# A change to a kernel

A Trainium2 kernel in raw Bass. Each change is traced through the code before it is run; then its result is given, and at the end why.

## The inputs

From the reference program:

~~~python
kernel_name = 'mk_xattn_ffn_d1_seqx_r4_418a57'
~~~

The reference program's inputs, by name, type and shape:

~~~text
x: float32 [16, 256, 512]
ctx_2048: float32 [16, 256, 512]
L0_ffn_w_gate: float32 [2048, 512]
L0_ffn_w_up: float32 [2048, 512]
L0_ffn_w_down: float32 [512, 2048]
~~~

## The kernel

This version passes the check below. Parts that the changes do not touch are left out, as marked.

~~~python
from collections import namedtuple
from contextlib import ExitStack
import concourse.bass as bass
from concourse import mybir
F32 = mybir.dt.float32
F32R = mybir.dt.float32r
BF16 = mybir.dt.bfloat16
F16 = mybir.dt.float16
ALU = mybir.AluOpType
ACT = mybir.ActivationFunctionType
AX = mybir.AxisListType
P = 128
HEADS, HD = 16, 32
EPS = 1e-5
# ... lines 15 to 18 left out
T_PAIR = 4
H_PAIR = 2 * HEADS
FILLS = H_PAIR // 4
LAG_T, LAG_V = 1, 3
PT, PT_LATER = 3, 4
# ... lines 24 to 30 stand in the diff
USES = FILLS + T_PAIR
Step = namedtuple("Step", "heads batches y_tiles fed")
FIRST = Step(range(HEADS, H_PAIR), 2, (2, 3), ())
SECOND = Step(range(H_PAIR), 2, (0, 1, 2, 3), (2, 3))
MIDDLE = Step(range(H_PAIR), 2, (0, 1, 2, 3), (0, 1, 2, 3))
LAST_HEADS = Step(range(HEADS), 0, (0, 1), (0, 1, 2, 3))
# ... lines 37 to 46 left out
Tail = namedtuple("Tail", "moments norm turned split")
TAIL = Tail({(22, 0): 0, (34, 1): 1},
            {(30, 1): 0, (32, 1): 1, (35, 0): 2, (35, 1): 3}, {(31, 0): 0, (33, 0): 1, (36, 0): 2, (36, 1): 3},
            {(36, 2): 0, (37, 0): 1, (37, 1): 2, (37, 2): 3})
TAIL_SECOND = TAIL._replace(norm={(30, 1): 0, (32, 1): 1, (35, 0): 2, (35, 1): 3},
# ... lines 52 to 63 stand in the diff
    if step is SECOND:
        return SECOND_INPUT_STATS, SECOND_INPUT_MOMENTS, SECOND_INPUT_NORM
    return INPUT_STATS, INPUT_MOMENTS, INPUT_NORM
W_BUFFERS = 5
# ... lines 68 to 73 left out
def ticks_of(step):
    if step is FIRST:
        return range(HEADS, H_PAIR + OVERLAP)
    return range(OVERLAP if step is SECOND else 0, TICKS)
def feed_forward_order(h_tiles, groups, kd, tiles):
    per, steps = h_tiles // groups, 3 * kd
    piece = steps // len(tiles)
# ... lines 81 to 83 left out
    for j in range(h_tiles):
        order += [("gate", j, 0, c) for c in range(steps)]
        for n, tile in enumerate(tiles):
# ... lines 87 to 89 left out
    assert per == 2 and len(tiles) in (2, 4)
    together = [(n, c) for n in range(3) for c in range(3)]
    together += [(0, 3), (0, 4), (1, 3), (1, 4), (2, 3), (0, 5), (2, 4), (1, 5), (2, 5)]
    order += [("down", groups - 1, tiles[n], c) for n, c in together if n < len(tiles)]
    for tile in tiles[3:]:
        order += down(groups - 1, tile)
    return order
def build(nc, x, ctx, gu_w, dn_w, out):
    batches, seq, dim = x.shape
    h_tiles = gu_w.shape[0]
    kd = dim // P
    groups = dn_w.shape[0]
    per = h_tiles // groups
    pairs = batches // 2
    assert seq == 2 * P and dim == HEADS * HD == 4 * P and batches % 2 == 0 and per == 2
# ... lines 105 to 111 stand in the diff
    for tiles, order in orders.items():
        ends[tiles] = {}
        for n, (kind, a, b, c) in enumerate(order):
            if c == (3 * kd if kind != "down" else 3 * per) - 1:
                ends[tiles].setdefault(part_of(tiles, n), []).append((kind, a, b))
# ... lines 117 to 121 left out
    with ExitStack() as stack:
# ... lines 123 to 129 left out
        dn_hi = sb("dn_hi", [P, h_tiles, dim], F32R)
        raw = sb("raw", [P, 2, 2 * kd * P])
        gu_raw, dn_raw = raw[:, 0], raw[:, 1].rearrange("p (t d) -> p t d", t=per)
        gu_lo = sb("gu_lo", [P, GU_LO, 2, kd, P], F32R)
        dn_lo = sb("dn_lo", [P, DN_LO, per, dim], F32R)
        gu_lo_dram = nc.dram_tensor("gu_lo_dram", (h_tiles, P, 2 * kd * P), F32, kind="Internal").ap()
        dn_lo_dram = nc.dram_tensor("dn_lo_dram", (groups, P, per, dim), F32, kind="Internal").ap()
# ... lines 137 to 141 left out
        x_pairs = sb("x_pairs", [P, 2, T_PAIR, dim])
        x_in = sb("x_in", [P, 2, dim])
        ctx_in = sb("ctx_in", [P, 2, dim])
        split = sb("split", [P, 4, 2 * P], F32R)
        stacks = sb("stacks", [P, 2, 4, 2, 2 * P], F32R)
        v_parts = sb("v_parts", [P, 2, HEADS, 3, VP], BF16)
# ... lines 148 to 150 left out
        v_rest = sb("v_rest", [P, 2, HEADS // 2, HD])
        heads_out = sb("heads_out", [P, 2, 2, 4, VP])
        quotient = sb("quotient", [P, 2, 2, 4])
        y_in = sb("y_in", [P, dim])
        neg_max = sb("neg_max", [P, 3, 2])
        in_stats, y_stats = sb("in_stats", [P, 2, 2, 6]), sb("y_stats", [P, 2, 4, 6])
        in_moments, y_moments = sb("in_moments", [P, 2, 2]), sb("y_moments", [P, T_PAIR, 2])
        in_var, y_var = sb("in_var", [P, 2]), sb("y_var", [P, T_PAIR])
        in_rstd, y_rstd = sb("in_rstd", [P, 2]), sb("y_rstd", [P, T_PAIR])
        minus_half = sb("minus_half", [P, 2])
        mask = sb("mask", [P, 2 * P])
        ident = sb("ident", [P, P])
        gate_ps, up_ps = ps("gate_ps"), ps("up_ps")
        down_ps = [ps("down_ps0"), ps("down_ps1")]
        score_ps, pt_ps, pv_ps, turn_ps = ps("score_ps"), ps("pt_ps"), ps("pv_ps"), ps("turn_ps")
        y_ps = (turn_ps, score_ps, pt_ps, pv_ps)
        first_y_ps = (None, None, score_ps, turn_ps)
        first_score_ps = (gate_ps, up_ps, *down_ps)
# ... lines 169 to 183 left out
        masked, p_lo_done, pv_reduced = sem("masked"), sem("p_lo_done"), sem("pv_reduced")
        pt_done = sem("pt_done")
        quotient_done, heads_scaled, x_att_added = sem("quotient_done"), sem("heads_scaled"), sem("x_att_added")
        in_stats_done, in_moments_done, in_var_done, in_normed = (
            sem("in_stats_done"), sem("in_moments_done"), sem("in_var_done"), sem("in_normed"))
        y_stats_done, y_moments_done, y_var_done, y_normed = (
            sem("y_stats_done"), sem("y_moments_done"), sem("y_var_done"), sem("y_normed"))
# ... lines 191 to 195 left out
        w_hi_done = [sem("w_hi_by_act_done"), sem("w_hi_by_pool_done")]
# ... lines 197 to 202 left out
        def heads(i, t):
            return H_PAIR * i + t - HEADS
        first_dma = 2 * H_PAIR - HEADS
# ... lines 206 to 210 left out
        def in_pairs(step):
            return not on_pe(step)
        def values_at(t, step):
            if step is FIRST:
                return [h for h in step.heads if t == min(h + LAG_V, H_PAIR + 1)]
            if not in_pairs(step):
                return [t - LAG_V] if t - LAG_V in step.heads else []
            return [h for h in (t - LAG_V - 1, t - LAG_V) if t % 2 == 0 and h in step.heads]
        def on_pe(step):
            return step in (FIRST, SECOND)
        def turned_at(t, step):
            if step is FIRST:
                return [h for h in step.heads if t == min(h + 2, H_PAIR)]
            return [t - LAG_T] if t - LAG_T in step.heads else []
        def pt_bank(n):
            return score_ps if n < HEADS and n % 2 == 1 else pt_ps
        def probs_of(n):
            if n < HEADS:
                return y_in[:, 0:3 * P] if n % 3 == 2 else probs[:, n % 3]
            return probs[:, (n + 1) % 2]
        def probs_left_by(n):
            return n - 3 if n <= HEADS else n - 2
        def turns(n):
            return 16 * ((n - first_dma) // PT_LATER + 1)
        def fills(i, g):
            return FILLS * i + g - FILLS // 2
        def stack_count(i, g):
            return STACK_INC * (FILLS // 2 * (i - 1) + g // 2 + g % 2)
        def direct(i, g):
            return i == 0 or (i, g) == (1, 0)
# ... lines 241 to 244 left out
        def split_into(i, g):
            if direct(i, g):
# ... lines 247 to 250 left out
        def x_loaded(n, tile):
            if n == 1:
                return w_buffers[-1].rearrange("p (t d) -> p t d", t=2)[:, tile]
            if n == 2:
                return y_in[:].rearrange("p (a d) -> p a d", a=2) if tile == 0 else h_full[:, :, 0:2 * P]
            if n == 3:
                return p_parts_room()[:, tile]
            return x_in[:, tile]
        def p_parts_room():
            room = p_parts[:].rearrange("p a b n -> p (a b n)").bitcast(F32)
            return room[:, 0:2 * dim].rearrange("p (t d) -> p t d", t=2)
        def x_ready(n):
            return {0: (x_in_loaded, 16), 1: (x_next_loaded, 16), 2: (x_early_loaded, 32), 3: (x_early_loaded, 48)}.get(
# ... lines 264 to 272 left out
        def ctx_half(n, half):
            return ctx_of(n).rearrange("p t (h d) -> p t h d", h=HEADS)[:, :, 8 * half:8 * half + 8, :]
# ... lines 275 to 278 left out
        def sums(i, k, tile, step):
            before = 0 if isinstance(i, int) and i == 1 else groups * (T_PAIR * (i - 1) - T_PAIR // 2)
            return before + len(step.fed) * k + tile - step.fed[0]
        def adds(i, k, tile, step):
            if len(step.fed) == 2:
                before = 0 if i == 1 else 2 + groups * T_PAIR * (pairs - 1)
                return before + tile - step.fed[0]
            return 2 + groups * T_PAIR * (i - 2) + T_PAIR * k + tile
        def row(array, i):
            if isinstance(i, int):
                return array[i]
# ... lines 290 to 295 stand in the diff
            g = fill_at(t, step)
            return None if g is None or direct(i, g) else g
        def y_split_at(t, part, step):
            tile = tail(step).split.get((t, part))
            return tile if tile in step.y_tiles else None
        def down_bank(a, tile, step):
            n = tile - step.fed[0]
            if a == groups - 1 and n >= 2:
                return (up_ps, down_ps[0])[n - 2]
            return down_ps[n % 2]
        def gates_ended(t, part, step):
            before = (t, part - 1) if part else (t - 1, 2)
            return [a for kind, a, _ in ends[step.fed].get(before, []) if kind == "gate"]
        def y_buffer(step, tile):
            if tile % 2 == 0:
                return y_in[:]
            return h_full[:, 1] if step is FIRST else v_rest[:].rearrange("p t h d -> p (t h d)")
        def y_bank(tile, step):
            return (first_y_ps if step is FIRST else y_ps)[tile]
        def attended(i):
            return x_pairs[:, i % 2]
        def fed_x(i):
            return x_pairs[:, (i - 1) % 2]
        def columns(step):
            return slice(P * step.fed[0], P * (step.fed[-1] + 1))
        pieces = h_tiles + groups
        w_buffers = [gu_raw] + [
            b.rearrange("p t d -> p (t d)") for b in (dn_raw, attended(1)[:, 0:2], attended(1)[:, 2:4], h_full[:], attended(0)[:, 0:2])]
# ... lines 324 to 329 left out
        def rounded_by(owner, count=None):
            return sum(owner_of(n) == owner for n in range(pieces if count is None else count))
        def hi_rounded(n):
            return w_hi_done[owner_of(n)], rounded_by(owner_of(n), n + 1)
        def pieces_at(t):
            return [n for n in range(EARLY_PIECES, pieces) if t == FIRST.heads[0] + 2 * (n - EARLY_PIECES) // 3]
# ... lines 336 to 372 left out
        def add_heads(engine, i, g):
            n = fills(i, g)
# ... lines 375 to 378 left out
            engine.tensor_tensor(values, values, quotient[:, n % 2].unsqueeze(3).broadcast_to([P, 2, 4, HD]), ALU.mult
# ... lines 380 to 382 left out
            xs = attended(i)[:, 2 * (g // 4):2 * (g // 4) + 2, (g % 4) * P:(g % 4 + 1) * P].rearrange(
                "p q (h d) -> p q h d", h=4)
            engine.tensor_tensor(xs, xs, values, ALU.add).then_inc(x_att_added, 1)
        @block.sync
        def _(sp):
            def load_batch(i, b):
                n = batch(i, b)
                if not none(n):
                    sp.wait_ge(turned, fills(i, 4 * b))
# ... lines 392 to 397 left out
            def load_x_2():
                sp.wait_ge(y_turned, tokens(0, T_PAIR - 1) + 1)
                for tile in range(2):
                    source = x_batch[2][:, tile]
                    if tile == 1:
                        source = source.rearrange("p (a d) -> p a d", a=2)
                    sp.dma_start(y_in[:] if tile == 0 else x_loaded(2, 1), source).then_inc(x_early_loaded, 16)
            def load_x_3():
                sp.wait_ge(in_normed, 6)
# ... lines 407 to 410 left out
            def load_piece(n):
                if n == pieces - 1:
                    sp.wait_ge(in_normed, 4)
                elif n >= W_BUFFERS:
# ... lines 415 to 420 left out
            def fill_stack(i, g):
                sp.wait_ge(turn_lo_done, fills(i, g) + 1)
                sp.sem_inc(sp_passed, 1)
                if not none(fills(i, g - 1)):
                    sp.wait_ge(scores_done, heads(i, 4 * (g - 1)))
                fill_from(sp, i, g, 0)
            def load_gu(j):
                buffer, loaded, _ = raw_gu(j)
                sp.dma_start(buffer, gu_w[j].rearrange("p u k n -> p (u k n)")).then_inc(loaded, 16)
            def load_dn(k):
                sp.dma_start(dn_raw, dn_w[k]).then_inc(dn_loaded, 16)
            def keep_gu_lo(j):
                sp.wait_ge(gu_lo_done, j + 1)
                sp.dma_start(gu_lo_dram[j], flat(gu_lo_of(1, j).bitcast(F32))).then_inc(gu_lo_stored[gu_room(j)], 16)
# ... lines 435 to 437 left out
            def load_gu_lo(n):
# ... lines 439 to 447 left out
                elif n >= GU_LO:
# ... lines 449 to 455 left out
            def load_dn_lo(n):
# ... lines 457 to 459 left out
                if n == 0:
                    sp.wait_ge(dn_lo_stored, 16 * groups)
                    sp.sem_inc(sp_passed, 1)
                    sp.wait_ge(down_done, groups * len(SECOND.fed))
                elif n >= DN_LO:
                    before = (i, k - DN_LO) if k >= DN_LO else (i - 1, k - DN_LO + groups)
                    step = MIDDLE if before[0] <= pairs else LAST
                    sp.wait_ge(down_done, sums(*before, step.fed[-1], step) + 1)
                b, _ = dn_lo_use(i, k)
                sp.dma_start(dn_lo[:, b].bitcast(F32), dn_lo_dram[k]).then_inc(dn_lo_loaded[b], 16)
            def load_x(i, step):
# ... lines 471 to 473 left out
                tiles = slice(step.y_tiles[0], step.y_tiles[-1] + 1)
                if len(step.y_tiles) == 2:
                    source = x_batch[0 if step is FIRST else batches - 1]
                else:
                    source = row(x_pair, i - 1)
                sp.dma_start(attended(i)[:, tiles], source).then_inc(x_att_loaded, 16)
# ... lines 480 to 483 left out
                sp.dma_start_transpose(pt_of(n), p_parts[:, n % PT].rearrange("p a n -> p (a n)")
                                       ).then_inc(pt_loaded[n % PT_LATER], 16)
            def attention(i, t, step):
                if t == 3 and step not in (FIRST, LAST):
# ... lines 488 to 495 stand in the diff
                    load_x_3()
                if t == 24 and step.batches == 2 and step is not FIRST:
                    load_batch(i, 2)
                if filled_at(i, t - 1, step) is not None:
                    fill_stack(i, filled_at(i, t - 1, step))
                if filled_at(i, t - 2, step) is not None:
                    fill_from(sp, i, filled_at(i, t - 2, step), 1)
                    if step is SECOND:
                        fill_from(sp, i, filled_at(i, t - 2, step), 2)
            def feed_forward(i, t, step):
                for part in range(3):
                    for kind, a, b in ends[step.fed].get((t, part), []):
                        if kind == "up" and step is SECOND:
# ... lines 509 to 513 left out
                        if kind == "up" and step is not SECOND:
                            load_gu_lo(h_tiles * (i - 2) + a + GU_LO)
                        if kind == "down" and b == step.fed[-1] and step is SECOND:
# ... lines 517 to 523 left out
                        if kind == "down" and b == step.fed[-1] and step is not SECOND:
                            load_dn_lo(groups * (i - 2) + a + DN_LO)
            def keep_made(t):
                made = [2] if t == ticks_of(SECOND)[0] + 2 else []
                for part in range(3):
                    made += [a + 3 for kind, a, _ in ends[SECOND.fed].get((t - 2, part), []) if kind == "up"]
                for j in made:
                    if j < h_tiles:
                        keep_gu_lo(j)
                    if j + 2 < h_tiles:
                        load_gu(j + 2)
            def store(i, step):
                if len(step.fed) == 2:
                    target = out_batch[0 if step is SECOND else batches - 1]
                else:
                    target = row(out_pair, i - 2)
                for tile in step.fed:
                    sp.wait_ge(down_free, 2 + adds(i, groups - 1, tile, step) + 1)
                    sp.sem_inc(sp_passed, 1)
                    sp.dma_start(target[:, tile - step.fed[0], :], fed_x(i)[:, tile, :]).then_inc(out_stored, 16)
                if step is LAST:
                    sp.wait_ge(out_stored, 16 * (tokens(i - 1, step.fed[-1]) + 1))
# ... lines 546 to 550 left out
            load_x(0, FIRST)
            for t in ticks_of(FIRST):
                attention(0, t, FIRST)
                for n in range(EARLY_PIECES) if t == FIRST.heads[0] else pieces_at(t - 1):
                    if n + W_BUFFERS < pieces:
                        load_piece(n + W_BUFFERS)
                if t == PIECES_READ:
                    for owner in range(2):
# ... lines 559 to 567 stand in the diff
                for t in ticks_of(step):
                    attention(i, t, step)
                    if step is SECOND:
                        keep_made(t)
# ... lines 572 to 574 left out
            run(1, SECOND)
            for i in range(2, pairs):
                run(i, MIDDLE)
            run(pairs, LAST_HEADS)
# ... lines 579 to 588 stand in the diff
                    n = batch(i, g // 4)
                    pe.wait_ge(ctx_next_loaded if n == 1 else ctx_loaded, loads(n))
                if fills(i, g):
                    pe.wait_ge(turn_lo_done, fills(i, g))
# ... lines 593 to 595 left out
                    pe.wait_ge(y_lo_done, tokens(0, 3) + 1)
                c = (g % 4) * P
                for n in range(2):
                    for tile in range(2):
# ... lines 600 to 613 stand in the diff
                                           start=n == 0, stop=n == 2)
                            if tile == 1 and n == 2:
                                mm.then_inc(scores_done, 1)
            def scores(i, t):
                pe.wait_ge(stack_loaded[t // 4 % 2][t % 4], stack_count(i, t // 4))
                pe.wait_ge(masked, 2 * heads(i, t))
                if t == 0 and i > 1:
                    pe.wait_ge(y_lo_done, tokens(i - 1, 1) + 1)
                if (i, t) == (1, 4):
                    pe.wait_ge(y_lo_done, tokens(0, 2) + 1)
                s = stacks[0:3 * HD, t // 4 % 2, t % 4]
                for tile in range(2):
                    mm = pe.matmul(score_ps[:, tile * 2 * P:(tile + 1) * 2 * P],
                                   s[:, 0, tile * P:(tile + 1) * P], s[:, 1, :], start=True, stop=True)
                mm.then_inc(scores_done, 1)
            def turn_probs(i, t):
                n = heads(i, t)
                pe.wait_ge(exp_done, 2 * n + 2)
                if n > HEADS:
                    pe.wait_ge(p_lo_done, n)
                elif n >= 2:
                    pe.wait_ge(p_lo_done, n - 1)
                for k in range(3):
                    mm = pe.transpose(pt_bank(n)[:, k * P:(k + 1) * P], probs_of(n)[:, k * P:(k + 1) * P], ident[:])
                mm.then_inc(pt_done, 1)
            def values(i, t, room):
# ... lines 640 to 649 left out
                for tile, blocks in enumerate((((0, 0),), ((1, 0), (2, 1)))):
                    for n, (b, keys) in enumerate(blocks):
                        for part in range(2):
                            mm = pe.matmul(pv_ps[:, (2 * room + tile) * 3 * VP:(2 * room + tile + 1) * 3 * VP],
                                           pt_of(n_head)[:, 3 * part + b],
                                           v_parts[:, keys, t % HEADS].rearrange("p a v -> p (a v)"),
                                           start=(n == 0 and part == 0),
                                           stop=(n == len(blocks) - 1 and part == 1))
                mm.then_inc(pv_done, 1)
# ... lines 659 to 665 stand in the diff
                if tile == 0:
                    pe.wait_ge(turn_lo_done, fills(i, 3 if step is LAST_HEADS else FILLS) + 1)
                for k in range(kd):
                    mm = pe.transpose(y_bank(tile, step)[:, k * P:(k + 1) * P],
                                      y_buffer(step, tile)[:, k * P:(k + 1) * P], ident[:])
                mm.then_inc(y_turned, 1)
            def product(i, n, step):
                kind, a, b, c = orders[step.fed][n]
                if kind == "down":
                    first = b == step.fed[0]
                    hh, term = divmod(c, 3)
                    term = (0, 2, 1)[term]
                    if c == 0:
                        if a == groups - 1 and b - step.fed[0] == 2:
                            pe.wait_ge(up_free, h_tiles * (i - 1) + h_tiles + 1)
                        else:
                            behind = {(groups - 1, 3): 3, (0, 0): 1}.get((a, b - step.fed[0]), 2)
                            if a == 0 or len(step.fed) == T_PAIR:
# ... lines 684 to 694 left out
                    mm = pe.matmul(down_bank(a, b, step)[:], (h_lo if term == 1 else h_hi)[:, hh, b * P:(b + 1) * P],
                                   dn_lo[:, dn_lo_buffer(i, a), hh] if term == 2 else dn_hi[:, per * a + hh],
                                   start=(c == 0 and (a == 0 or len(step.fed) == T_PAIR)),
                                   stop=(c == 3 * per - 1 and (a == groups - 1 or len(step.fed) == T_PAIR)))
# ... lines 699 to 702 left out
                k, term = divmod(c, 3)
                if c == 0:
                    pe.wait_ge((gate_free, up_free)[u], h_tiles * (i - 1) + a + 1)
                if c == 0 and u == 1 and a == 0:
                    pe.wait_ge(down_free, adds(i, 0, step.fed[0], step) + 1)
# ... lines 708 to 712 left out
                        pe.wait_ge(gu_lo_loaded[buffer], count)
                mm = pe.matmul((gate_ps, up_ps)[u][:, columns(step)],
                               gu_lo_of(i, a)[:, u, k] if term == 2 else gu_hi[:, a, u, k],
                               (yt_lo if term == 1 else yt_hi)[:, k, columns(step)], start=(c == 0), stop=(c == 3 * kd - 1))
# ... lines 717 to 727 stand in the diff
                    for h in turned_at(t, step):
                        turn_probs(i, h)
                if part == 1:
                    for room, h in enumerate(values_at(t, step)):
# ... lines 732 to 745 stand in the diff
                        if part_of(step.fed, n) == (t, part):
                            product(i, n, step)
            def run(i, step):
                for t in ticks_of(step):
                    for part in range(3):
                        at(i, t, part, step)
                        if step is FIRST and t >= H_PAIR:
                            at(1, t - H_PAIR, part, SECOND)
            pe.wait_ge(consts_ready, 2)
            for n in range(WARM_FIRST):
# ... lines 756 to 764 stand in the diff
            run(pairs, LAST_HEADS)
            run(pairs + 1, LAST)
        @block.vector
        def _(dve):
            def stats_counted(n):
                return 2 * n + 2 + (1 if n >= 2 else 0)
            def input_stats(i, b, tile):
# ... lines 772 to 774 left out
                if (n, tile) == (2, 1):
                    for half in range(2):
                        dve.bn_stats(in_stats[:, tile, half], x_loaded(n, tile)[:, half]).then_inc(in_stats_done, 1)
                    return
                source = y_in[:] if (n, tile) == (2, 0) else x_loaded(n, tile)
                dve.bn_stats(in_stats[:, tile, 0], source).then_inc(in_stats_done, 1)
            def input_moments(i, b):
                n = batch(i, b)
                dve.wait_ge(in_stats_done, stats_counted(n))
                dve.sem_inc(dve_passed, 1)
                for tile in range(2):
                    parts = 2 if (n, tile) == (2, 1) else 1
# ... lines 787 to 793 stand in the diff
                if n in (1, 2, 3):
                    dve.wait_ge(turned, fills(i, 4 * b))
                for tile in range(2):
# ... lines 797 to 802 stand in the diff
                dve.wait_ge(x_att_added, fills(i, g) + 1)
                for n in range(2):
                    dve.bn_stats(y_stats[:, n, g % 4, :], attended(i)[:, 2 * (g // 4) + n, (g % 4) * P:(g % 4 + 1) * P]
                                 ).then_inc(y_stats_done, 1)
            def y_moments_of(i, half):
                dve.wait_ge(y_stats_done, 2 * fills(i, 4 * half + 4))
                dve.sem_inc(dve_passed, 1)
                for tile in range(2):
                    dve.bn_aggr(y_moments[:, 2 * half + tile, :],
                                y_stats[:, tile].rearrange("p c s -> p (c s)")).then_inc(y_moments_done, 1)
                dve.wait_ge(y_moments_done, tokens(i, 2 * half) + 2)
                var = y_moments[:, 2 * half:2 * half + 2, 1]
                dve.scalar_tensor_tensor(out=y_var[:, 2 * half:2 * half + 2], in0=var, scalar=EPS, in1=var,
                                         op0=ALU.add, op1=ALU.max).then_inc(y_var_done, 1)
            def y_norm(i, tile, step):
                if tile % 2 == 0:
                    dve.wait_ge(y_rstd_done, batch(i, tile // 2) + 1)
                elif step is FIRST:
                    for owner in range(2):
                        dve.wait_ge(w_hi_done[owner], rounded_by(owner))
                if tile >= 2 and tile - 2 in step.y_tiles:
# ... lines 824 to 829 stand in the diff
                dve.wait_ge(scores_done, heads(i, t) + 1)
                n = probs_left_by(heads(i, t))
                if n >= first_dma:
                    dve.wait_ge(p_lo_done, n + 1)
                elif n >= 0:
                    dve.wait_ge(pt_done, n + 1)
                dve.sem_inc(dve_passed, 1)
                scored = first_score_ps[t % 4] if direct(i, t // 4) else score_ps
                for tile, (lo, hi, m) in enumerate(((0, P, P), (P, 3 * P, 0))):
                    dve.tensor_tensor_reduce(probs_of(heads(i, t))[:, lo:hi], scored[:, tile * 2 * P:tile * 2 * P + hi - lo],
                                             mask[:, m:], -SCALE, -NEG, ALU.add, ALU.min,
                                             neg_max[:, heads(i, t) % 3, tile:tile + 1]).then_inc(masked, 1)
            def split_qk_lo(i, g):
                dve.wait_ge(turn_hi_done, fills(i, g) + 1)
                parts = split_into(i, g)
                dve.tensor_tensor(parts[:, 1:4:2, :], turn_ps[:].rearrange("p (a n) -> p a n", a=2),
                                  parts[:, 0:4:2, :].bitcast(F32), ALU.subtract).then_inc(turn_lo_done, 1)
            def split_y_lo(i, tile, step):
                dve.wait_ge(y_hi_done, tokens(i, tile) + 1)
                cols = slice(tile * P, (tile + 1) * P)
                dve.tensor_tensor(yt_lo[:, :, cols], y_bank(tile, step)[:].rearrange("p (k n) -> p k n", k=kd),
                                  yt_hi[:, :, cols].bitcast(F32), ALU.subtract).then_inc(y_lo_done, 1)
            def split_probs_lo(i, t):
                dve.wait_ge(p_hi_done, heads(i, t) + 1)
                n = heads(i, t)
                if n < first_dma:
                    dve.scalar_tensor_tensor(out=pt_of(n)[:, 3:6].rearrange("p a n -> p (a n)"), in0=pt_bank(n)[:, 0:3 * P],
                                             scalar=P_SCALE, in1=pt_of(n)[:, 0:3].rearrange("p a n -> p (a n)"),
                                             op0=ALU.mult, op1=ALU.subtract).then_inc(p_lo_done, 1)
                    return
                dve.scalar_tensor_tensor(out=p_parts[:, heads(i, t) % PT, 1, :], in0=probs_of(n), scalar=P_SCALE,
                                         in1=p_parts[:, heads(i, t) % PT, 0, :], op0=ALU.mult, op1=ALU.subtract
                                         ).then_inc(p_lo_done, 1)
            def collect_heads(i, hs, step):
                t = hs[-1]
                dve.wait_ge(pv_done, heads(i, t) + 1)
                n = fills(i, t // 4)
# ... lines 867 to 869 left out
                dve.tensor_reduce(heads_out[:, n % 2, :, hs[0] % 4:hs[0] % 4 + k, :].rearrange("p q h v -> p h q v"),
                                  pv_ps[:, 0:6 * VP * k].rearrange("p (h q a v) -> p h q v a", h=k, q=2, a=3),
                                  AX.X, ALU.add).then_inc(pv_reduced, k)
# ... lines 873 to 880 left out
            def gated(i, j, step):
# ... lines 882 to 884 left out
                dve.scalar_tensor_tensor(out=hf, in0=hf, scalar=1.0, in1=gate_ps[:, columns(step)], op0=ALU.add, op1=ALU.mult
                                         ).then_inc(gate_free, 1)
            def hidden(i, j, step):
# ... lines 888 to 891 left out
                dve.scalar_tensor_tensor(out=hf, in0=hf, scalar=0.5, in1=up_ps[:, columns(step)], op0=ALU.mult, op1=ALU.mult
                                         ).then_inc(up_free, 1)
            def split_h_lo(i, j, step):
                dve.wait_ge(h_hi_done, h_tiles * (i - 1) + j + 1)
                dve.tensor_tensor(h_lo[:, j % per, columns(step)], h_full[:, j % 2, columns(step)],
                                  h_hi[:, j % per, columns(step)].bitcast(F32), ALU.subtract).then_inc(h_lo_done, 1)
            def add_down(i, k, tile, step):
                if k < groups - 1 and len(step.fed) == 2:
                    return
                dve.wait_ge(down_done, sums(i, k, tile, step) + 1)
                if k and len(step.fed) == T_PAIR:
                    dve.wait_ge(down_free, 2 + adds(i, k, tile, step) - T_PAIR + 1)
                x = fed_x(i)[:, tile, :]
# ... lines 905 to 915 stand in the diff
                    gated(i, j, step)
                if part == 1 and values_at(t, step):
                    collect_heads(i, values_at(t, step), step)
                stats_at, moments_at, norm_at = inputs_of(step)
                if (t, part) in stats_at and stats_at[t, part][0] <= step.batches:
                    input_stats(i, *stats_at[t, part])
                if moments_at.get((t, part), 3) <= step.batches:
                    input_moments(i, moments_at[t, part])
                if norm_at.get((t, part), 3) <= step.batches:
# ... lines 925 to 927 left out
                if 2 * tail(step).moments.get((t, part), T_PAIR) in step.y_tiles:
                    y_moments_of(i, tail(step).moments[t, part])
                if tail(step).norm.get((t, part)) in step.y_tiles:
                    y_norm(i, tail(step).norm[t, part], step)
                if step is SECOND:
                    for kind, a, b in ends[step.fed].get((t, part - 1) if part else (t - 1, 2), []):
                        if kind == "up":
                            split_h_lo(i, a, step)
                for kind, a, b in ends[step.fed].get((t, part), []):
                    if kind == "up":
                        hidden(i, a, step)
                    if kind == "down" and step is not SECOND:
# ... lines 940 to 946 stand in the diff
                    for tile in step.fed:
                        add_down(i, groups - 1, tile, step)
            def run(i, step):
                for t in ticks_of(step):
                    for part in range(3):
                        at(i, t, part, step)
                        if step is FIRST and t >= H_PAIR:
                            at(1, t - H_PAIR, part, SECOND)
# ... lines 955 to 962 left out
            split_qk_lo(0, FIRST.heads[0] // 4)
            run(0, FIRST)
            run(1, SECOND)
# ... lines 966 to 970 left out
        def _(act):
            def exponentials(i, t):
                for tile, (lo, hi) in enumerate(((0, P), (P, 3 * P))):
                    act.wait_ge(masked, 2 * heads(i, t) + tile + 1)
# ... lines 975 to 977 left out
            def split_qk_hi(i, g):
                act.wait_ge(turned, fills(i, g) + 1)
                if direct(i, g):
                    if g >= FIRST.heads[0] // 4 + 2:
                        act.wait_ge(scores_done, heads(i, 4 * (g - 1)))
                else:
                    before = g - 2 if i == 1 else g - 1
                    if (i, before) != (1, -1) and not direct(i, before):
                        for j in range(4):
                            act.wait_ge(stack_loaded[before % 2][j], stack_count(i, before))
                act.activation(split_into(i, g)[:, 0:4:2, :], turn_ps[:].rearrange("p (a n) -> p a n", a=2), ACT.Copy
                               ).then_inc(turn_hi_done, 1)
            def fill_stack(i, g):
                act.wait_ge(turn_lo_done, fills(i, g) + 1)
                if not none(fills(i, g - 1)):
                    act.wait_ge(scores_done, heads(i, 4 * (g - 1)))
                fill_from(act, i, g, 2)
            def split_y_hi(i, tile, step):
                act.wait_ge(y_turned, tokens(i, tile) + 1)
                if step.fed and tile == step.fed[0]:
# ... lines 998 to 1015 left out
            def values_first(i, b, half):
                n = batch(i, b)
                act.wait_ge(ctx_next_loaded if n == 1 else ctx_loaded, loads(n))
                if not none(n):
                    act.wait_ge(pv_done, HEADS * n - HEADS // 2 + 8 * half)
# ... lines 1021 to 1027 left out
            def tanh(i, j, step):
# ... lines 1029 to 1031 left out
                act.activation(h_full[:, j % 2, columns(step)], gate_ps[:, columns(step)], ACT.Tanh, scale=0.5).then_inc(tanh_done, 1)
# ... lines 1033 to 1035 left out
            def weights_hi(n):
                act.wait_ge(w_loaded[w_buffer_of(n)], w_load_count(n))
                act.activation(hi_weights(n), w_buffers[w_buffer_of(n)], ACT.Copy).then_inc(w_hi_done[0], 1)
            def at(i, t, part, step):
                if part == 0 and fill_at(t, step) is not None and not in_pairs(step):
                    split_qk_hi(i, fill_at(t, step))
                if part == 1 and on_pe(step):
                    for h in turned_at(t, step):
                        split_probs_hi(i, h)
                if part == 1 and t in step.heads:
                    exponentials(i, t)
                    if not on_pe(step):
                        split_probs_hi(i, t)
                if part == 1 and fill_at(t, step) is not None and in_pairs(step):
                    split_qk_hi(i, fill_at(t, step))
# ... lines 1051 to 1054 left out
                if part == 2 and filled_at(i, t - 1, step) is not None and step is not SECOND:
# ... lines 1056 to 1058 left out
                if y_split_at(t, part, step) is not None:
                    split_y_hi(i, y_split_at(t, part, step), step)
                for kind, a, b in ends[step.fed].get((t, part), []):
# ... lines 1062 to 1065 left out
                if step is FIRST and part == 2:
# ... lines 1067 to 1069 left out
            def run(i, step):
                for t in ticks_of(step):
                    for part in range(3):
                        at(i, t, part, step)
                        if step is FIRST and t >= H_PAIR:
                            at(1, t - H_PAIR, part, SECOND)
            values_first(0, 1, 0)
            split_qk_hi(0, FIRST.heads[0] // 4)
# ... lines 1078 to 1081 left out
            run(0, FIRST)
            run(1, SECOND)
# ... lines 1084 to 1088 left out
        def _(pool):
            def input_rstd(i, b):
                pool.wait_ge(in_var_done, batch(i, b) + 1)
                pool.tensor_tensor(in_rstd[:], in_var[:], minus_half[:], ALU.pow).then_inc(in_rstd_done, 1)
            def y_rstd_of(i, half):
                pool.wait_ge(y_var_done, batch(i, half) + 1)
                tiles = slice(2 * half, 2 * half + 2)
                pool.tensor_tensor(y_rstd[:, tiles], y_var[:, tiles], minus_half[:], ALU.pow).then_inc(y_rstd_done, 1)
            def values_rest(i, b, half):
# ... lines 1098 to 1103 left out
                pool.tensor_tensor(v_rest[:], ctx_half(batch(i, b), half),
                                   v_parts[:, :, h, 0, 0:HD], ALU.subtract).then_inc(v_rest_done, 1)
            def values_third(i, b, half):
                pool.wait_ge(v2_done, 2 * batch(i, b) + half + 1)
                h = slice(8 * half, 8 * half + 8)
                pool.tensor_tensor(v_parts[:, :, h, 2, 0:HD], v_rest[:], v_parts[:, :, h, 1, 0:HD],
                                   ALU.subtract).then_inc(v_ready, 1)
            def split_h_lo(i, j, step):
                pool.wait_ge(h_hi_done, h_tiles * (i - 1) + j + 1)
                pool.tensor_tensor(h_lo[:, j % per, columns(step)], h_full[:, j % 2, columns(step)],
                                   h_hi[:, j % per, columns(step)].bitcast(F32), ALU.subtract).then_inc(h_lo_done, 1)
            def weights_gu_lo(j):
# ... lines 1116 to 1118 left out
                for n in range(LO_PARTS):
                    cols = slice(n * 2 * kd * P // LO_PARTS, (n + 1) * 2 * kd * P // LO_PARTS)
                    op = pool.tensor_tensor(flat(gu_lo_of(1, j))[:, cols], raw[:, cols],
                                            flat(gu_hi[:, j].bitcast(F32))[:, cols], ALU.subtract)
                op.then_inc(gu_lo_done, 1)
            def weights_dn_lo(k):
                if k:
                    pool.wait_ge(dn_loaded, 16 * k)
                for n in range(LO_PARTS):
                    h, cols = n * per // LO_PARTS, slice(n % (LO_PARTS // per) * dim * per // LO_PARTS,
                                                         (n % (LO_PARTS // per) + 1) * dim * per // LO_PARTS)
                    op = pool.tensor_tensor(dn_lo[:, 0, h, cols], dn_raw[:, h, cols],
                                            dn_hi[:, per * k + h, cols].bitcast(F32), ALU.subtract)
                op.then_inc(dn_lo_done, 1)
            def weights_hi(n):
                pool.wait_ge(w_loaded[w_buffer_of(n)], w_load_count(n))
                pool.tensor_copy(hi_weights(n), w_buffers[w_buffer_of(n)]).then_inc(w_hi_done[1], 1)
            def at(i, t, part, step):
                if step is FIRST and part == 2:
# ... lines 1138 to 1147 left out
                if inputs_of(step)[1].get((t, part), 3) <= step.batches:
                    input_rstd(i, inputs_of(step)[1][t, part])
                if 2 * tail(step).moments.get((t, part), T_PAIR) in step.y_tiles:
                    y_rstd_of(i, tail(step).moments[t, part])
                for kind, a, b in ends[step.fed].get((t, part), []):
# ... lines 1153 to 1163 left out
                if step is FIRST and (t, part) in GU_LO_MADE:
                    for owner in range(2):
                        pool.wait_ge(w_hi_done[owner], rounded_by(owner))
# ... lines 1167 to 1175 left out
            pool.memset(ident[:], 0.0).then_inc(zeroed, 1)
            pool.memset(mask[:], 0.0).then_inc(zeroed, 1)
# ... lines 1178 to 1184 left out
            pool.wait_ge(in_normed, 2)
# ... lines 1186 to 1199 left out
def kernel(x, ctx_2048, L0_ffn_w_gate, L0_ffn_w_up, L0_ffn_w_down):
# ... lines 1201 to 1204 left out
    hidden, dim = L0_ffn_w_gate.shape
# ... lines 1206 to 1218 left out
~~~

## The check

Each version is built for the chip and then run in the instruction-level simulator with its race detector on. The run must end, and the outputs must be finite and agree with the reference within bounds. A version can fail by a data race, a semaphore race, a deadlock, NaN or inf, wrong values, a read of memory that it has not written, or a refusal by the build. The simulator fills memory that was never written with NaN and refuses most reads of bytes that still belong to an earlier tile. The race detector takes semaphore waits and drains, with what follows from them, as order. Queue order serves between TensorE's matmuls and transposes, except in the row-tile case below; on another engine it does not order a compute instruction's write after an earlier compute instruction's read, whatever the distance. It also counts as data races, when nothing orders them, two engines on one PSUM bank and 32-partition quadrant, reads included; two matmuls from different row tiles of one tiling mode into one bank and quadrant; and two Pool instructions in which different Q7 cores both read or both write the same 16 partitions, the cores being counted from each operand's start partition. A wait on an engine's compute instruction covers its earlier compute instructions. Most reads of SBUF or PSUM bytes last written under another tensor's name are refused, padding included.

## Change 1, to the kernel above

~~~diff
--- before.py
+++ after.py
@@ -24,7 +24,9 @@
 TICKS = H_PAIR + 6
 MM_TICK = {4: 15, 2: 14}
 OVERLAP = 4
-WARM_FIRST = 14
+LEAD = 8
+WARM_FIRST = 18
+WARM_SCORES = 4
 WARM_TURN = 12
 WARM_PARTS = (0, 2)
 STACK_INC = 16 * 3
@@ -52,12 +54,13 @@
                             turned={(31, 0): 0, (33, 0): 1, (36, 0): 2, (36, 1): 3},
                             split={(31, 2): 0, (33, 2): 1, (37, 1): 2, (37, 2): 3})
 SUMS_SECOND = (37, 2)
-TAIL_FIRST = Tail({(33, 1): 1}, {(34, 0): 2, (34, 1): 3}, {(34, 1): 2, (34, 2): 3}, {(34, 2): 2, (35, 0): 3})
+TAIL_FIRST = Tail({(33, 1): 1}, {(33, 2): 2, (34, 0): 3}, {(34, 0): 2, (34, 1): 3}, {(34, 0): 2, (34, 1): 3})
+SUBTRACTED_FIRST = {(34, 1): 2, (34, 2): 3}
 def tail(step):
     return TAIL_FIRST if step is FIRST else TAIL_SECOND if step is SECOND else TAIL
-SECOND_INPUT_STATS = {(6, 2): (1, 0), (7, 1): (1, 1), (18, 2): (2, 0), (19, 2): (2, 1)}
-SECOND_INPUT_MOMENTS = {(7, 2): 1, (20, 2): 2}
-SECOND_INPUT_NORM = {(9, 1): 1, (25, 1): 2}
+SECOND_INPUT_STATS = {(7, 1): (1, 0), (8, 0): (1, 1), (18, 2): (2, 0), (19, 2): (2, 1)}
+SECOND_INPUT_MOMENTS = {(8, 1): 1, (20, 2): 2}
+SECOND_INPUT_NORM = {(10, 0): 1, (25, 1): 2}
 def inputs_of(step):
     if step is FIRST:
         return FIRST_INPUT_STATS, FIRST_INPUT_MOMENTS, FIRST_INPUT_NORM
@@ -105,7 +108,10 @@
     orders = {tiles: feed_forward_order(h_tiles, groups, kd, tiles) for tiles in (SECOND.fed, MIDDLE.fed, LAST.fed)}
     def part_of(tiles, n):
         m = MM_TICK[len(tiles)]
+        if tiles == SECOND.fed and n < LEAD:
+            return OVERLAP - 1, 2 * n // LEAD
         start = ticks_of(SECOND)[0] if tiles == SECOND.fed else 0
+        n -= LEAD if tiles == SECOND.fed else 0
         t = min(n // m, TICKS - 1 - start)
         return t + start, min((n - m * t) // (m // 3), 2)
     ends = {(): {}}
@@ -290,6 +296,8 @@
             names = "abcd"[:len(array.shape) - 1]
             return array[bass.ds(i, 1)].rearrange(f"z {' '.join(names)} -> (z a) {' '.join(names[1:])}")
         def fill_at(t, step):
+            if step is SECOND and t < 2:
+                return t or None
             if t % 4 == 0 and t in step.heads and t // 4 + 1 <= (3 if step is LAST_HEADS else FILLS):
                 return t // 4 + 1
         def filled_at(i, t, step):
@@ -488,8 +496,6 @@
                     load_x(i, step)
                 if t - 1 in step.heads and not on_pe(step):
                     turn_probs(i, t - 1)
-                if step is SECOND and t == OVERLAP:
-                    load_x_2()
                 if t == 8 and step.batches >= 1:
                     load_batch(i, 1)
                 if step is SECOND and t == 10:
@@ -559,9 +565,11 @@
                         sp.wait_ge(w_hi_done[owner], rounded_by(owner))
                 if t >= H_PAIR:
                     attention(1, t - H_PAIR, SECOND)
-            for n in range(2):
-                keep_gu_lo(n)
-                load_gu(n + 2)
+            keep_gu_lo(0)
+            load_gu(2)
+            load_x_2()
+            keep_gu_lo(1)
+            load_gu(3)
             keep_dn_lo(0)
             load_dn(1)
             def run(i, step):
@@ -579,10 +587,10 @@
             run(pairs + 1, LAST)
         @block.tensor
         def _(pe):
-            def keep_busy(splits=0):
+            def keep_busy(splits=0, bank=turn_ps):
                 if splits:
                     pe.wait_ge(turn_lo_done, splits)
-                pe.matmul(turn_ps[:], ident[:].bitcast(BF16)[:, 0:P], mask[:].bitcast(BF16), start=True, stop=True)
+                pe.matmul(bank[:], ident[:].bitcast(BF16)[:, 0:P], mask[:].bitcast(BF16), start=True, stop=True)
             def turn_qk(i, g):
                 if g % 4 == 0:
                     pe.wait_ge(in_normed, 2 * batch(i, g // 4) + 2)
@@ -600,14 +608,16 @@
                         source = x_in[:, tile, c:c + P] if n == 0 else ctx_block(batch(i, g // 4), tile, c)
                         mm = pe.transpose(turn_ps[:, (2 * n + tile) * P:(2 * n + tile + 1) * P], source, ident[:])
                 mm.then_inc(turned, 1)
-            def group_scores(i, g):
+            def pair_scores(h):
+                i, t = divmod(h, H_PAIR)
+                g = t // 4
                 pe.wait_ge(turn_lo_done, fills(i, g) + 1)
-                if heads(i, 4 * g):
-                    pe.wait_ge(masked, 2 * heads(i, 4 * g))
+                if heads(i, t) >= 4:
+                    pe.wait_ge(masked, 2 * (heads(i, t) - 2))
                 parts = split_into(i, g)
                 for tile in range(2):
                     for n, (q, k) in enumerate(((0, 2), (0, 3), (1, 2))):
-                        for j in range(4):
+                        for j in (t % 4, t % 4 + 1):
                             rows = slice(HD * j, HD * (j + 1))
                             mm = pe.matmul(first_score_ps[j][:, tile * 2 * P:(tile + 1) * 2 * P],
                                            parts[rows, q, tile * P:(tile + 1) * P], parts[rows, k, :],
@@ -659,7 +669,7 @@
             def turn_y(i, tile, step):
                 if step is FIRST and tile == step.y_tiles[0]:
                     for n in range(WARM_TURN):
-                        keep_busy(fills(1, 1) + 1)
+                        keep_busy(bank=gate_ps)
                 pe.wait_ge(y_normed, tokens(i, tile) + 1)
                 if step is FIRST and tile == 3:
                     pe.wait_ge(turn_lo_done, fills(1, 1) + 1)
@@ -717,11 +727,12 @@
                 if c == 3 * kd - 1:
                     mm.then_inc((gate_done, up_done)[u], 1)
             def at(i, t, part, step):
-                if part == 0 and t in step.heads:
-                    if not direct(i, t // 4):
-                        scores(i, t)
-                    elif t % 4 == 0:
-                        group_scores(i, t // 4)
+                if step is FIRST and (t, part) == (HEADS, 0):
+                    pair_scores(t)
+                if step is FIRST and part == 0 and t % 2 == 0 and t < H_PAIR + OVERLAP - 2:
+                    pair_scores(t + 2)
+                if part == 0 and t in step.heads and not direct(i, t // 4):
+                    scores(i, t)
                 if part == 0 and fill_at(t, step) is not None and not in_pairs(step):
                     turn_qk(i, fill_at(t, step))
                 if part == 1 and on_pe(step):
@@ -732,14 +743,17 @@
                         values(i, h, room)
                 if part == 1 and fill_at(t, step) is not None and in_pairs(step):
                     turn_qk(i, fill_at(t, step))
-                if step is FIRST and t < H_PAIR and t % 4 and part in WARM_PARTS:
+                if step is FIRST and t < H_PAIR and t % 4 and part in WARM_PARTS and (t % 4, part) != (1, 0):
                     keep_busy(fills(0, t // 4 + 1) + 1)
-                if step is FIRST and H_PAIR < t < H_PAIR + OVERLAP - 1:
-                    keep_busy(fills(1, 1) + 1)
-                    keep_busy(fills(1, 1) + 1)
+                if step is FIRST and t == H_PAIR + 1:
+                    pe.wait_ge(masked, 2 * heads(1, 0) + 2)
+                    keep_busy(bank=gate_ps)
+                    keep_busy(bank=gate_ps)
                 if tail(step).turned.get((t, part)) in step.y_tiles:
                     turn_y(i, tail(step).turned[t, part], step)
-                if step.fed and (t, part) == (ticks_of(step)[0], 0):
+                if step.fed and (t, part) == (OVERLAP - 1 if step is SECOND else ticks_of(step)[0], 0):
+                    for owner in range(2) if step is SECOND else ():
+                        pe.wait_ge(w_hi_done[owner], rounded_by(owner))
                     pe.wait_ge(y_lo_done, tokens(i - 1, 1 if step is LAST else T_PAIR - 1) + 1)
                 if step.fed:
                     for n in range(len(orders[step.fed])):
@@ -756,9 +770,9 @@
                 keep_busy()
             pe.wait_ge(consts_ready, 4)
             turn_qk(0, FIRST.heads[0] // 4)
+            for n in range(WARM_SCORES):
+                keep_busy(bank=down_ps[1])
             run(0, FIRST)
-            for owner in range(2):
-                pe.wait_ge(w_hi_done[owner], rounded_by(owner))
             run(1, SECOND)
             for i in range(2, pairs):
                 run(i, MIDDLE)
@@ -787,7 +801,9 @@
                     dve.bn_aggr(in_moments[:, tile, :], in_stats[:, tile, 0:parts].rearrange("p c s -> p (c s)")
                                 ).then_inc(in_moments_done, 1)
                 dve.wait_ge(in_moments_done, 2 * n + 2)
-                dve.tensor_scalar(in_var[:], in_moments[:, :, 1], EPS, None, ALU.add).then_inc(in_var_done, 1)
+                var = in_moments[:, :, 1]
+                dve.scalar_tensor_tensor(out=in_var[:], in0=var, scalar=EPS, in1=var, op0=ALU.add, op1=ALU.max
+                                         ).then_inc(in_var_done, 1)
             def input_norm(i, b):
                 n = batch(i, b)
                 dve.wait_ge(in_rstd_done, n + 1)
@@ -797,6 +813,12 @@
                     normed = x_in[:, tile]
                     if n == 2:
                         normed = normed.rearrange("p (a d) -> p a d", a=2)
+                    if n in (1, 2, 3):
+                        rstd = in_rstd[:, tile:tile + 1]
+                        rstd = rstd.unsqueeze(2).broadcast_to([P, 2, dim // 2]) if n == 2 else rstd.broadcast_to([P, dim])
+                        dve.scalar_tensor_tensor(out=normed, in0=x_loaded(n, tile), scalar=in_moments[:, tile, 0:1],
+                                                 in1=rstd, op0=ALU.subtract, op1=ALU.mult).then_inc(in_normed, 1)
+                        continue
                     dve.tensor_scalar(normed, x_loaded(n, tile), in_moments[:, tile, 0:1],
                                       in_rstd[:, tile:tile + 1], ALU.subtract, ALU.mult).then_inc(in_normed, 1)
             def y_stats_of(i, g):
@@ -824,6 +846,12 @@
                     dve.wait_ge(y_turned, tokens(i, tile - 1))
                 if tile == 1:
                     dve.wait_ge(v_ready, 2 * batch(i, 2) + 1 if step.batches == 2 else 2 * batch(i, 0) + 2)
+                if on_pe(step):
+                    dve.scalar_tensor_tensor(out=y_buffer(step, tile), in0=attended(i)[:, tile, :],
+                                             scalar=y_moments[:, tile, 0:1],
+                                             in1=y_rstd[:, tile:tile + 1].broadcast_to([P, dim]),
+                                             op0=ALU.subtract, op1=ALU.mult).then_inc(y_normed, 1)
+                    return
                 dve.tensor_scalar(y_buffer(step, tile), attended(i)[:, tile, :], y_moments[:, tile, 0:1],
                                   y_rstd[:, tile:tile + 1], ALU.subtract, ALU.mult).then_inc(y_normed, 1)
             def mask_scores(i, t, step):
@@ -905,11 +933,16 @@
                 dve.tensor_tensor(x, x, down_bank(k, tile, step)[:], ALU.add
                                   ).then_inc(down_free, 1)
             def at(i, t, part, step):
+                if step is SECOND and part == 0 and t < OVERLAP:
+                    for h in turned_at(t - 1, step):
+                        split_probs_lo(i, h)
                 if part == 0 and t in step.heads:
                     mask_scores(i, t, step)
-                if part == (2 if in_pairs(step) else 1) and fill_at(t, step) is not None:
+                if step is FIRST and part == 0 and fill_at(t - 1, step) is not None:
+                    split_qk_lo(i, fill_at(t - 1, step))
+                if step is not FIRST and part == (2 if in_pairs(step) else 1) and fill_at(t, step) is not None:
                     split_qk_lo(i, fill_at(t, step))
-                if part == 2:
+                if part == 2 and not (step is SECOND and t < OVERLAP - 1):
                     for h in turned_at(t, step) if on_pe(step) else [t] if t in step.heads else []:
                         split_probs_lo(i, h)
                 for j in gates_ended(t, part, step):
@@ -940,7 +973,7 @@
                         add_down(i, a, b, step)
                     if step is MIDDLE and (kind, a, b) == ("down", groups - 1, 0):
                         split_y_lo(i, T_PAIR - 1, step)
-                tile = y_split_at(t, part, step)
+                tile = SUBTRACTED_FIRST.get((t, part)) if step is FIRST else y_split_at(t, part, step)
                 if tile is not None and not (step is MIDDLE and tile == T_PAIR - 1):
                     split_y_lo(i, tile, step)
                 if step is SECOND and (t, part) == SUMS_SECOND:
~~~

### Trace

1. The hunks in order.
- Constants: `LEAD = 8`, `WARM_FIRST = 18`, `WARM_SCORES = 4`.
- `TAIL_FIRST` moves norm, turn and hi split of tiles 2 and 3 earlier. `SUBTRACTED_FIRST` places the lo splits. The batch 2 stats, moments and norm of `SECOND` move later.
- `part_of` puts the first 8 products of `SECOND` at tick 3.
- `fill_at` moves fill (1,1) from tick 0 to tick 1.
- SP: `load_x_2` moves between the two `keep_gu_lo` calls, writing y_in and h_full.
- PE: `keep_busy` takes a bank; `pair_scores` replaces `group_scores` (gate_ps, up_ps, down_ps). Warm matmuls go into gate_ps and down_ps[1], and the `w_hi_done` wait moves.
- DVE: in_var, input norm and y norm become `scalar_tensor_tensor`. `split_qk_lo` and `split_probs_lo` move.

2. Score calls. (16,0) emits `pair_scores(16)` and then 18. Even ticks emit t+2 up to t=32, which gives h=34, or (1,2). Every direct head from 16 to 35 is scored once, and `scores_done` rises by 2 per pair, so head n still has count n+1. Coverage closes.

3. Is a score bank reused before it is masked? The pair of heads n, n+1 overwrites the banks of n-4, n-3. The wait is `masked >= 2*(n-2)`, so heads 0..n-3 are masked. At t=18, n=4 needs masked 4, given by DVE at (17,0). At t=32, n=18 needs 32, which is head 15, from (31,0). Both are issued earlier. Head j always uses rows 32j and bank j, so no two row tiles of that mode share a bank. Closed by the masked wait.

4. Do the pairs wait on a split that DVE reaches too late? Fill 5 turns at (16,0) and is split at (17,0); pair 20 at t=18 wants `turn_lo_done` 2. Fill 8 turns at 28 and is split at (29,0); pair 32 at t=30 wants `fills(1,0)+1` = 5. The mask before the split at 29 needs pair 28, issued at t=26. The warm matmul at (17,0) is excluded by `(t % 4, part) != (1, 0)`. ACT's hi split for g=6 waits `scores_done` 4, reached by pair 18 at t=16. No cycle.

5. Warm matmuls in gate_ps. At t=33 PE waits masked `2*16+2` = 34, so head 16, the last score in gate_ps, has been read. The mask is issued by DVE at (32,0), before it. The twelve at (34,0) and the gate products at (35,0) follow on PE. Closed.

6. Warm matmuls in down_ps[1]. Four 128-row matmuls precede `pair_scores(18)`, whose rows 96:128 write the same bank. Is that a conflict across row tiles? The first use the whole array, the second a 32-row mode, so they are not two row tiles of one tiling mode. The Trainium skill's tensor page says matmuls start and complete in program order, and no engine reads the bank between. The head's own `start=True` discards the warm data. This is accepted, with a small residue over how the detector classes a full-height matmul.

7. Fill (1,1). `t or None` gives None at 0 and 1 at tick 1. PE turns it at (33,0), after pair 34 at (32,0), so `turned` 6 covers every direct score read. DVE splits it at SECOND (1,1), giving `turn_lo_done` 6. `turn_y` tile 3 at (34,1) wants exactly `fills(1,1)+1` = 6 before it overwrites turn_ps. SP fills at ticks 2 and 3, before scores(1,4). SP's tick 3 now has its left-out load code before the second and third fill; whether that waits on something late is not printed.

8. Probabilities. DVE handles head 16 at SECOND (2,0), head 17 at (3,0), head 18 at (3,2) and head 19 at (4,2); none is missed or doubled. PE's transpose of 17 at (2,1) wants `p_lo_done` 17, given at (2,0). That of 18 at (3,1) wants 18, given at (3,0). The mask of 18 at (2,0) wants `pt_done` 17, given by PE at (1,1), and the mask of 19 wants 18, given at (2,1). Order is preserved without a cycle.

9. y tail. Moments at (33,1), norm of tile 2 at (33,2). It writes y_in, which head 14's probabilities used: DVE waited `p_hi_done` for 14 and 15 at (32,2), which stands behind their transposes. PE then overwrites score_ps with tile 2 at (34,0). Head 15's transpose lay there, and DVE's lo read at (32,2) precedes the `y_normed` increment, so that wait covers it. Tile 3 norm at (34,0) waits both `w_hi_done` before touching h_full. Lo splits at (34,1) and (34,2) wait `y_hi_done`, from ACT at (34,0) and (34,1). Closed.

10. Lead products. At SECOND (3,0) PE waits both `w_hi_done` and `y_lo_done` 2, given by DVE at (34,2), emitted earlier. That also covers masks 16 to 18, so gate_ps and up_ps are free. Mask 19 is in down_ps[1], which the eight gate products do not touch. n=0..3 run in part 0 and 4..7 in part 1; n=8 falls at (4,0), so order is kept. Gate 0 ends with n=11 at (4,0), up 0 with n=23 at (5,0), and the gated step lands at (4,1). Term 2 wants gu_lo 0, and the Pool schedule `GU_LO_MADE` is left out. It lies in `FIRST`, but its tick relative to 35 cannot be checked.

11. `load_x_2` waits `y_turned` 2 before writing y_in and h_full columns 0:256. Tanh writes columns 256:512, so the two are disjoint. The stats at (7,1) read the loaded data. Norm at (10,0) waits `turned` 8, from turn (1,3) at tick 8, and precedes turn (1,4) at 12. SP's `load_x_3` at tick 10 waits `in_normed` 6; DVE reaches it needing only group 2 stacks, loaded already. No loop.

12. New operands. `scalar_tensor_tensor` computes (x - mean) * rstd, the same value. For n=2 the shapes are [P,2,256] for y_in, h_full and the broadcast. For n=1 and 3 they are [P,512]. Everything is in SBUF from partition 0. For in_var, max(var+EPS, var) equals var+EPS. The pointer scalar in_moments was waited on through `in_moments_done`, and rstd through `in_rstd_done` and `y_rstd_done`. Legal.

13. Weighing. No printed line shows a fault. The riskiest new access is the early gate product into gate_ps, closed by masked 34 and `y_lo_done` 2. The residue is the down_ps[1] warm-up and the left-out Pool and SP lines. The forecast is a pass.

Verdict before the run: it passes the check (chance of passing: 77 in 100).

### Result

The version read memory that it had not written, or went out of bounds.

~~~text
RuntimeError: Attempt to read data for sbuf tensor gu_lo (id: 9) accessed memory that's uninitialized
~~~

## Trying a fix

The message names only `gu_lo`; its id 9 is the tensor's number, and no engine or instruction is given. The printed engine read is `gu_lo_of(i, a)[:, u, k]`, taken by term 2 of a gate or up product. With `LEAD = 8`, `part_of` puts gate 0, c = 0 to 7, at SECOND tick 3, which is FIRST tick 35. So c = 2 already reads tile 0's low part in part 0. The waits moved there are on `w_hi_done` and `y_lo_done`; neither is on the `gu_lo_done` that Pool's `weights_gu_lo(0)`, which writes the buffer only after the high weights, raises at its end. Step 10 left this timing open. Likely the left-out waits do not cover the earlier start. A repair must order the first low-part read after `gu_lo_done`. Doing so at term 2 keeps the lead, and guards every SECOND tile.

~~~diff
--- before.py
+++ after.py
@@ -722,4 +722,6 @@
                         buffer, count = gu_lo_use(i, a)
                         pe.wait_ge(gu_lo_loaded[buffer], count)
+                if step is SECOND and c == 2:
+                    pe.wait_ge(gu_lo_done, a + 1)
                 mm = pe.matmul((gate_ps, up_ps)[u][:, columns(step)],
                                gu_lo_of(i, a)[:, u, k] if term == 2 else gu_hi[:, a, u, k],
~~~

`gu_lo_done` rises once per tile, on Pool's last instruction for that tile, so count a + 1 covers every column that term 2 reads, and later increments follow the counted ones. The new risk is a deadlock, if left-out Pool work ahead of tile 0 needs a PE product behind the wait; the work for FIRST should need only earlier PE results. The larger doubt is that the left-out lines already hold this wait and another access of `gu_lo` fails. Chance of passing: 50 in 100.

The patched version read memory that it had not written, or went out of bounds.

~~~text
RuntimeError: Attempt to read data for sbuf tensor gu_lo (id: 9) accessed memory that's uninitialized
~~~

### A second try, on top of the first

The first cause was wrong: with `gu_lo_done` awaited at term 2, the same message returns. It again names only tensor `gu_lo`, id 9, and no instruction. The fault is in `fill_at`: for SECOND and t < 2 it returns `t or None`, and negative ticks also satisfy t < 2. In `attention`, SP asks for `filled_at(i, t - 1, step)` and `filled_at(i, t - 2, step)`. At SECOND tick 0 these give g = -1 and -2, at tick 1 the second gives -1 again. `direct` rejects neither, so SP issues fills for groups never split. The first one's source is likely a room in `gu_lo`, chosen in left-out lines. Before the change both ticks gave None. A repair must return 1 at tick 1 alone; mending `fill_at` cures every caller.

~~~diff
--- before.py
+++ after.py
@@ -298,5 +298,5 @@
         def fill_at(t, step):
             if step is SECOND and t < 2:
-                return t or None
+                return 1 if t == 1 else None
             if t % 4 == 0 and t in step.heads and t // 4 + 1 <= (3 if step is LAST_HEADS else FILLS):
                 return t // 4 + 1
~~~

Ticks -2, -1 and 0 now give None, so SP fills group 1 only, at SECOND ticks 2 and 3, after DVE's split at tick 1. The three unwanted fills, and the extra counts they put on the stack semaphores, are gone. The `gu_lo_done` wait of the first try stays; it orders a read that needs that order anyway. The risk left is a second fault in the warm matmuls across row tiles, or in left-out SP loads at tick 3. Chance of passing: 85 in 100.

The patched version passed the check.

The run confirms that with `fill_at` mended the version passes; it was not run on a chip. This is a cure, and the lead, `pair_scores` and the moved tail all stay. "The three unwanted fills" is false: three group lookups on SP issue five fills there, parts 0, 1 and 2 of group -1 and parts 1 and 2 of group -2. "Before the change both ticks gave None" holds for the arguments -1 and -2 only: at SECOND tick 1, `t - 1` = 0 then gave group 1. The first try's `gu_lo_done` wait rested on a guess at left-out lines; it did not cure the fault. That the source lies in `gu_lo` stays likely.

## Why change 1 failed

A schedule function answers for whatever tick its callers pass, and in Python every nonzero number is truthy, so `t or None` keeps negative ticks. Before the change, -1 and -2 failed `t % 4 == 0`, and SP skipped them. The wait in `fill_stack(1, -1)`, `turn_lo_done` at `fills(1, -1) + 1` = 4, is met by the splits of older groups, so it does not guard the source of these fills.

A chip would likely be harmed too (not run). At 16 per DMA, as `STACK_INC = 16 * 3` suggests, group -1 adds 48 to each `stack_loaded[1]` semaphore, exactly `stack_count(1, 1)`. `scores(1, 4)` could then pass that wait before its own stack has landed. The rule against reading unwritten bytes is the check's; the index fault is in the code.

The trace in hindsight. In step 7, "`t or None` gives None at 0 and 1 at tick 1" is true, but "SP fills at ticks 2 and 3" is false as a full account: SP also fills at ticks 0 and 1. The step evaluated the function only at those ticks and assumed that the callers' arguments stay at 0 or above.

The printed calls with `t - 1` and `t - 2`, together with `attention(1, t - H_PAIR, SECOND)` starting from tick 0, were enough to show otherwise. The exact tensor was not derivable, but a fill of a group that does not exist was.

Step 13's "No printed line shows a fault" falls with it. Step 10 looked at a real unknown, the time at which Pool makes `gu_lo` 0, but the wait added there left the message unchanged. The possible row-tile conflict that step 6 left open is not a fault in the check: the patched version keeps those warm matmuls.

To carry over. When a schedule function gains a special case such as `t < 2` with a truthiness test, evaluate it for every argument its callers pass at the first ticks, including `t - 1` and `t - 2`, where negative values are truthy.
